# A change to a kernel

A Trainium2 kernel in raw Bass. Each change is traced through the code before it is run; then its result is given, and at the end why.

## The inputs

The reference program's inputs, by name, type and shape:

~~~text
x: float32 [3125, 64]
src: int32 [53125]
dst: int32 [53125]
edge_attr_8: float32 [53125, 8]
L0_gnn_Wq: float32 [64, 64]
L0_gnn_bq: float32 [64]
L0_gnn_Wk: float32 [64, 64]
L0_gnn_bk: float32 [64]
L0_gnn_Wv: float32 [64, 64]
L0_gnn_bv: float32 [64]
L0_gnn_Wo: float32 [64, 64]
L0_gnn_bo: float32 [64]
L1_gnn_W_P_w: float32 [64, 128]
L1_gnn_W_P_b: float32 [128]
L1_gnn_W_pos: float32 [1, 128]
L1_gnn_qT: float32 [2, 128, 128]
L1_gnn_kT: float32 [2, 128, 128]
L1_gnn_vT: float32 [2, 128, 128]
L1_gnn_ln_scale: float32 [2, 128]
L1_gnn_ln_bias: float32 [2, 128]
L1_gnn_inv_w: float32 [128, 64]
L1_gnn_inv_b: float32 [64]
~~~

## The kernel

This version passes the check below. Parts that the changes do not touch are left out, as marked.

~~~python
# ... lines 1 to 3 stand in the diff
P = 128
N = 3125
E = 53125
D0, H0 = 64, 8
DM, H1 = 128, 4
LAYERS = 2
NB = -(-N // P)
NPAD = NB * P
TG = 4
SLOTS = 4
RING = 10
HI = 32
W0P = 2 + H0
VW0 = 96
PB = 512 // VW0
NP = -(-NB // PB)
BIG = 1.0e38
CB = 4
EC = -(-E // P)
TAIL = E - (EC - 1) * P
# ... lines 24 to 30 stand in the diff
FAR = -1000
CLAMPED = "the vector engine clamps the block numbers to the last block"
PC = EC // 4
STEPS = 3
# ... lines 35 to 45 stand in the diff
    per, first = 4 * (2 * NB + 1) // STEPS // 4, 4 * NG // 4
    at = lambda n: min(CG, max(0, (n - per) * CG // (first - per - 3)))
    return range(at(g), at(g + 1))
assert turned_groups(NG - 1).stop == CG
assert all(m // (PC // EG) < (g + 1) * STEPS // (2 * NB + 1) for g in range(NG) for m in turned_groups(g))
def build(nc, x, src, dst, edge_attr, wq, bq, wk, bk, wv, bv, wo, bo, wp, wpb, wpos, qT, kT, vT,
          ln_scale, ln_bias, inv_w, inv_b, out):
    f32, i32, f16, bf16 = mybir.dt.float32, mybir.dt.int32, mybir.dt.float16, mybir.dt.bfloat16
    ALU = mybir.AluOpType
    ACT = mybir.ActivationFunctionType
    AX = mybir.AxisListType
    ds = bass.ds
    ctx = ExitStack()
    with ctx:
        def sb(name, shape, dt=f32):
# ... lines 61 to 63 left out
        def sem(name):
            return ctx.enter_context(nc.semaphore(name))
        def sems(name, n):
            return [sem(f"{name}{k}") for k in range(n)]
        sorted_d = dram("sorted_d", [P * T, W0P])
        segT0_d = dram("segT0_d", [T, P], bf16)
        segT1_d = dram("segT1_d", [T, P], bf16)
        kv0_d = dram("kv0_d", [NPAD, 2 * D0])
        kv1_d = [dram(f"kv1_{l}_d", [NPAD, 2 * DM]) for l in range(LAYERS)]
        ident = sb("ident", [P, P])
        ident16 = sb("ident16", [P, P], f16)
# ... lines 75 to 77 left out
        after = sb("after", [P, P])
        iota = sb("iota", [P, P])
        iota16 = sb("iota16", [P, P], f16)
        ones16 = sb("ones16", [P, P], f16)
        node = sb("node", [P, 1])
        S0 = sb("S0", [P, T, W0P])
        rows0 = sb("rows0", [P, EC], i32)
# ... lines 85 to 89 left out
        span0 = sb("span0", [1, HI], i32)
        lane1 = sb("lane1", [P, EC], f16)
        low1 = sb("low1", [P, EC], f16)
        high1 = sb("high1", [P, EC], f16)
        back1 = sb("back1", [P, EC])
# ... lines 95 to 98 left out
        def taker(tensor, taken):
            at = [taken]
            def take(*shape, dt=f32):
                size = 1
                for n in shape:
                    size *= n
                words = size if dt in (f32, i32) else -(-size // 2)
                ap = tensor[:, at[0]:at[0] + words]
                at[0] += words
                if dt is not f32:
                    ap = ap.bitcast(dt)[:, 0:size]
                if len(shape) == 2:
                    ap = ap.rearrange("p (a b) -> p a b", a=shape[0])
                if len(shape) == 3:
                    ap = ap.rearrange("p (a b c) -> p a b c", a=shape[0], b=shape[1])
                return ap
            return take
        take = taker(arena, 18944)
        src1, dst1 = take(EC, dt=i32), take(EC, dt=i32)
        digit_i = take(EC, dt=i32)
        khi, klo = take(EC, dt=f16), take(EC, dt=f16)
        keyc = take(EC)
# ... lines 121 to 137 stand in the diff
        ge0 = take(T)[0:HI]
        step0 = take(NP - 1, T)[32:33]
        attr = work[:, P:P + EC * H0].rearrange("p (a b) -> p a b", a=EC)
        kvst = attr.rearrange("p a b -> p (a b)")[:, 0:NB * 2 * D0].rearrange("p (a b) -> p a b", a=NB)
        take = taker(arena, 0)
        hs_early, sq_early = take(NB, D0), take(NB, D0)
        take = taker(arena, FREE * TG * D0)
        blk_f = take(EC, dt=f16)
        tot1, cnt1, end1, base1, ge1 = take(NB), take(NB), take(NB), take(NB), take(T)[0:NB]
        cnt1_i = take(NB, dt=i32)
        sel1, endp1 = take(NB)[0:NB], take(2)[0:NB, 0:1]
        word_i = take(EC, dt=i32)
        A1 = take(NB, EC, dt=f16)
        M1 = take(NB, PC)
        place1 = take(EC, dt=i32)
        place_f = take(EC)
# ... lines 154 to 157 left out
        take = taker(arena, 0)
        emb = take(NB, DM)
        res = take(NB, DM)
        embT = take(2, CB * P)
        dev = take(2, CB, DM)
# ... lines 163 to 166 left out
        take = taker(work, 0)
# ... lines 168 to 171 left out
        take = taker(work, 2 * TG * P)
        bwd = take(H0 + 1, T + 2)
        bwd_flat = bwd.rearrange("p a b -> p (a b)")
        take = taker(work, 2 * TG * P + 4 * BC * P // 2 + 2 * TG * DM)
        vw0 = take(2, TG, VW0)
        take = taker(work, 2 * TG * P + 4 * BC * P // 2 + 2 * TG * DM)
        lanes = take(2 * INV, EG, P, dt=f16)
# ... lines 179 to 195 left out
        hT = kv_flat[0:D0 + 2, 0:NPAD]
        near = SLOTS * TG * 2 * D0
        kv_near = kv_flat[:, 0:near].rearrange("p (a b c) -> p a b c", a=SLOTS, b=TG)
        take = taker(kv_flat, near)
        stairs = take(INV, EG, T, dt=f16)
# ... lines 201 to 205 left out
        take = taker(chunks, 0)
# ... lines 207 to 216 left out
        PS = ctx.enter_context(nc.psum_tensor("PS", [P, 8 * 512], f32))
        banks = [PS[:, n * 512:(n + 1) * 512] for n in range(8)]
# ... lines 219 to 226 left out
        s_oh = sem("s_oh")
        s_ohu = sem("s_ohu")
        s_scan = sem("s_scan")
        s_tiles = sem("s_tiles")
        s_starts = sem("s_starts")
        s_seed = sem("s_seed")
        s_look0 = sem("s_look0")
        s_ge0 = sem("s_ge0")
        s_blk0 = sem("s_blk0")
        s_span = sem("s_span")
        s_at = sem("s_at")
        s_ats = sem("s_ats")
        s_diag = sem("s_diag")
        s_bc = sem("s_bc")
        s_look = sem("s_look")
        s_first = sem("s_first")
        s_h = sem("s_h")
        s_hs = sem("s_hs")
        s_more = sem("s_more")
        s_row = sem("s_row")
        s_pay = sem("s_pay")
        s_paya = sem("s_paya")
        s_sc0 = sem("s_sc0")
# ... lines 250 to 255 stand in the diff
        s_scan1 = sem("s_scan1")
        s_place1 = sem("s_place1")
        s_ge1 = sem("s_ge1")
        s_blk1 = sem("s_blk1")
        s_row1 = sem("s_row1")
        s_lane1 = sem("s_lane1")
        s_stair = sem("s_stair")
        s_turn1 = sem("s_turn1")
        s_x = sem("s_x")
        s_w = sem("s_w")
        s_zero = sem("s_zero")
        s_var = sem("s_var")
        s_std = sem("s_std")
        s_hn = sem("s_hn")
# ... lines 270 to 327 left out
        s_yT = sem("s_yT")
        s_fin = sem("s_fin")
        s_add = sem("s_add")
        s_kv0 = sems("s_kv0_", SLOTS)
        s_kv1 = sems("s_kv1_", RING)
        s_segb0 = sems("s_segb0_", 4)
        s_segb1 = sems("s_segb1_", 4)
        vcount = [0]
        def vstep(ins):
            vcount[0] += 1
            ins.then_inc(s_v, 1)
            nc.vector.wait_ge(s_v, vcount[0])
        def since(eng, semaphore, value):
            if value > 0:
# ... lines 342 to 350 stand in the diff
        COUNTS, BEFORE = banks[7][:, 0:NB], banks[7][:, 32:32 + NB]
        BLOCKS1 = banks[7][:, 0:T]
        def loads_sync(sp):
            most = (EC - 1) * P
            sp.wait_ge(s_tail, 1)
            for to, at in ((src1, src), (dst1, dst)):
                sp.dma_start(to[:, 0:EC - 1], at[0:most].rearrange("(p t) -> p t", p=P)).then_inc(s_ends, 16)
                sp.dma_start(to[0:TAIL, EC - 1:EC], at[most:E].rearrange("(p t) -> p t", t=1)
                             ).then_inc(s_ends, 16)
            load_x(sp)
            sp.dma_start(attr[:, 0:EC - 1, :], edge_attr[0:most].rearrange("(p t) h -> p t h", p=P)
                         ).then_inc(s_attr, 16)
            sp.dma_start(attr[0:TAIL, EC - 1, :], edge_attr[most:E]).then_inc(s_attr, 16)
            load_weights(sp)
            sp.wait_ge(s_pat, 1)
            sp.dma_start(sorted_d.rearrange("(p t) w -> p t w", p=P), S0[:, :, :]).then_inc(s_fill, 16)
# ... lines 367 to 381 stand in the diff
            vstep(nc.vector.tensor_copy(khi, digit_i))
            vstep(nc.vector.tensor_scalar(digit_i, dst1, P - 1, None, ALU.bitwise_and))
            vstep(nc.vector.tensor_copy(klo, digit_i))
            nc.vector.tensor_scalar(keyc, dst1, -2048.0, None, ALU.add).then_inc(s_key, 1)
        def payload_vector(dve):
            dve.wait_ge(s_key, 1)
            dve.wait_ge(s_fill, 16)
            nc.vector.tensor_scalar(S0[:, 0:EC, 0:1], dst1.unsqueeze(2), 1.0, None, ALU.add)
            nc.vector.tensor_copy(S0[:, 0:EC, 1:2].bitcast(i32), src1.unsqueeze(2)).then_inc(s_pay, 1)
        def sort_vector(dve):
            for g in range(NEG):
                since(dve, s_ohu, g - 1)
                onehots(g, g % 2)
            payload_vector(dve)
            dve.wait_ge(s_ohu, NEG)
            vstep(nc.vector.tensor_copy(cnt, H))
            vstep(nc.vector.tensor_tensor_scan(incl, ones[0:HI, :], cnt, 0.0, ALU.mult, ALU.add))
            nc.vector.tensor_tensor(seed, incl, cnt, ALU.subtract).then_inc(s_seed, 1)
            vstep(nc.vector.tensor_scalar(tiles_i, incl[:, P - 1:P], float(P - 1), None, ALU.add))
            vstep(nc.vector.tensor_scalar(tiles_i, tiles_i, 7, None, ALU.logical_shift_right))
# ... lines 402 to 417 stand in the diff
                    onehots(g + 1, 1 - b)
                for j in range(EG):
                    c = g * EG + j
                    u, k = c // 2, c % 2
                    if k == 0:
                        since(dve, s_first, u - 1)
                        dve.wait_ge(s_bc, u + 1)
                    nc.vector.scalar_tensor_tensor(
                        scr[:, u % 2, k, 0:(k + 1) * P], KEYS[u % 2][:, 0:(k + 1) * P], keyc[:, c:c + 1],
                        ones_below[:, (1 - k) * P:2 * P], ALU.is_equal, ALU.mult,
                        accum_out=rank[:, s, j:j + 1])
# ... lines 429 to 457 stand in the diff
            vstep(nc.vector.tensor_scalar(blk_bc, BLOCKS0, float(NB - 1), None, ALU.min))
            nc.vector.tensor_copy(blk0, blk_bc[0:1, :])
            for k in range(NP - 1):
                done = nc.vector.tensor_scalar(step0[:, k, :], blk_bc[32:33, :], float(PB * (k + 1)), float(512 - PB * VW0),
                                               ALU.is_ge, ALU.mult)
            vstep(done)
            for k in range(1, NP - 1):
                vstep(nc.vector.tensor_tensor(step0[:, 0, :], step0[:, 0, :], step0[:, k, :], ALU.add))
            vstep(nc.vector.scalar_tensor_tensor(off0, blk_bc[32:33, :], float(VW0), step0[:, 0, :], ALU.mult,
                                                 ALU.add))
            nc.vector.tensor_copy(span0[:, :], SPAN).then_inc(s_span, 1)
            vstep(nc.vector.tensor_scalar(blk_bc, blk_bc, float(P), 1.0, ALU.mult, ALU.add))
        def sort_tensor(pe):
            nc.tensor.matmul(H, zeros16[:, 0:HI], zeros16, start=True, stop=True, skip_group_check=True)
            def count(b, j):
                return nc.tensor.matmul(H, A16[:, b, j, :], B16[:, b, j, :], start=False,
                                        stop=True, skip_group_check=True)
            for g in range(NEG):
                pe.wait_ge(s_oh, g + 1)
# ... lines 477 to 480 left out
            nc.tensor.matmul(H, ident[0:HI, 0:HI], seed, start=True, stop=True,
                             skip_group_check=True).then_inc(s_h, 1)
            pe.wait_ge(s_tiles, 1)
            nc.tensor.matmul(STARTS, above[0:HI, 0:HI], tiles_f, start=True, stop=True).then_inc(s_starts, 1)
            def transposes(g, b):
                pe.wait_ge(s_oh, NEG + g + 1)
                since(pe, s_ats, g)
                for j in range(EG):
                    done = nc.tensor.transpose(ATP[:, j, :], A16[:, b, j, :], ident16[:, :])
                done.then_inc(s_at, 1)
            pe.wait_ge(s_look0, 1)
            nc.tensor.matmul(SPAN, look[:, 1:2], ident[0:HI, 0:HI], start=True, stop=True)
            pe.wait_ge(s_ge0, 1)
            nc.tensor.matmul(BLOCKS0, ones[0:HI, :], ge0, start=True, stop=True).then_inc(s_blk0, 1)
# ... lines 495 to 504 stand in the diff
                    pe.wait_ge(s_hs, u + 1)
                    count(b, 2 * k)
# ... lines 507 to 526 stand in the diff
            nc.scalar.copy(S0[:, 0:EC - 1, 2:W0P], attr[:, 0:EC - 1, :])
            nc.scalar.copy(S0[0:TAIL, EC - 1, 2:W0P], attr[0:TAIL, EC - 1, :]).then_inc(s_paya, 1)
            act.wait_ge(s_paya, 1)
        def sort_scalar(act):
            act.wait_ge(s_key, 1)
            def diagonals(u):
                for c in (2 * u, 2 * u + 1):
                    done = nc.scalar.activation(diag[:, c % (2 * EG), :], ident16[:, :], ACT.Copy,
                                                scale=keyc[:, c:c + 1])
# ... lines 536 to 546 stand in the diff
            transposed(0, 0)
# ... lines 548 to 564 stand in the diff
                    in_=S0[0:n, c, :], in_offset=None).then_inc(s_sc0, 16)
        def scatters_gpsimd(gp):
            gp.wait_ge(s_fill, 16)
            gp.wait_ge(s_pay, 1)
            gp.wait_ge(s_paya, 1)
            for q in range(NQ):
                scatter0_gpsimd(gp, q)
        def group_vector(dve):
            vstep(nc.vector.tensor_scalar(word_i, src1, 7, None, ALU.logical_shift_right))
            vstep(nc.vector.tensor_copy(blk_f, word_i))
            vstep(nc.vector.tensor_scalar(word_i, src1, P - 1, None, ALU.bitwise_and))
            vstep(nc.vector.scalar_tensor_tensor(place_f, dst1, float(P), word_i, ALU.mult, ALU.add))
            vstep(nc.vector.tensor_scalar(back1[:, :], src1, float(NPAD), None, ALU.is_lt))
            vstep(nc.vector.scalar_tensor_tensor(place1, place_f, 1.0, back1[:, :], ALU.add, ALU.mult))
            vstep(nc.vector.tensor_scalar(word_i, place1, LOW - 1, None, ALU.bitwise_and))
# ... lines 580 to 583 left out
            for b in range(NB):
                done = nc.vector.tensor_scalar(A1[:, b, :], blk_f, float(b), None, ALU.is_equal, ALU.add,
# ... lines 586 to 588 left out
            vstep(nc.vector.tensor_scalar(cnt1_i, COUNTS, float(P - 1), None, ALU.add))
# ... lines 590 to 592 left out
            vstep(nc.vector.tensor_tensor(base1, end1, cnt1, ALU.subtract))
            vstep(nc.vector.scalar_tensor_tensor(base1, base1, float(P), BEFORE, ALU.mult, ALU.add))
# ... lines 595 to 599 left out
            vstep(nc.vector.tensor_scalar(blk1, BLOCKS1[64:65, :], float(NB - 1), None, ALU.min))
        def group_step(dve, k, n):
            cols = slice(k * PC, (k + 1) * PC)
            if n < NB:
                if n == 0:
                    since(dve, s_row1, k)
                    if k == 0:
                        dve.wait_ge(s_tot1, 1)
                nc.vector.tensor_tensor_scan(M1[:, n, :], ones1, A1[:, n, cols], base1[:, n:n + 1],
                                             ALU.mult, ALU.add).then_inc(s_scan1, 1)
            elif n < 2 * NB:
# ... lines 611 to 614 left out
                nc.vector.tensor_tensor(M1[:, b, :], M1[:, b, :], A1[:, b, cols], ALU.mult).then_inc(s_place1, 1)
            else:
                dve.wait_ge(s_place1, (k + 1) * NB)
                vstep(nc.vector.tensor_reduce(place_f[:, cols], M1.rearrange("p b t -> p t b"), AX.X, ALU.add))
                vstep(nc.vector.tensor_copy(place1[:, cols], place_f[:, cols]))
                vstep(nc.vector.tensor_scalar(digit1, place1[:, cols], 7, None, ALU.logical_shift_right))
                nc.vector.tensor_scalar(back1[:, cols], digit1, -1.0, 0.5, ALU.mult, ALU.add)
                vstep(nc.vector.tensor_scalar(word_i[:, cols], place1[:, cols], P - 1, None, ALU.bitwise_and))
                nc.vector.tensor_copy(lane1[:, cols], word_i[:, cols]).then_inc(s_row1, 1)
                dve.wait_ge(s_row1, k + 1)
        def lanes_vector(dve, m):
            s = 2 * (m % INV)
            since(dve, s_turn1, m - INV + 1)
            for j in range(EG):
                c = m * EG + j
                for n, word in enumerate((low1, high1)):
                    done = nc.vector.tensor_scalar(lanes[:, s + n, j, :], iota16[:, :], lane1[:, c:c + 1],
                                                   word[:, c:c + 1], ALU.is_equal, ALU.mult)
            done.then_inc(s_lane1, 1)
        def stairs_scalar(act, m):
            act.wait_ge(s_row1, m * EG // PC + 1)
            since(act, s_turn1, m - INV + 1)
# ... lines 637 to 641 left out
        def turn_tensor(pe, m):
# ... lines 643 to 645 left out
            for j in range(EG):
                c = m * EG + j
                for n in range(2):
                    done = nc.tensor.matmul(STAIRS[n], lanes[:, s + n, j, :], stairs[:, m % INV, j, :], start=c == 0,
                                            stop=c == EC - 1)
            done.then_inc(s_turn1, 1)
        def turned_vector(dve):
# ... lines 653 to 661 left out
            for n in range(2):
                nc.vector.tensor_tensor(words[n][:, 0:1], sums[n][:, 0:1], sums[n][:, T - 1:T], ALU.add)
                done = nc.vector.tensor_tensor(words[n][:, 1:T], sums[n][:, 1:T], sums[n][:, 0:T - 1], ALU.subtract)
            vstep(done)
            vstep(nc.vector.scalar_tensor_tensor(word, words[1], float(LOW), words[0], ALU.mult, ALU.add))
            vstep(nc.vector.tensor_scalar(none, word, 0.0, float(FAR), ALU.is_equal, ALU.mult))
            vstep(nc.vector.tensor_scalar(word, word, 0.5, -1.0, ALU.mult, ALU.add))
            vstep(nc.vector.tensor_scalar(word_n, word, 0.0, None, ALU.max))
            vstep(nc.vector.tensor_scalar(S1[:, :, 0:1], word_n.unsqueeze(2), P - 1, None, ALU.bitwise_and))
            vstep(nc.vector.tensor_tensor(S1[:, :, 0:1], S1[:, :, 0:1], none.unsqueeze(2), ALU.add))
            nc.vector.tensor_scalar(S1[:, :, 1:2], word_n.unsqueeze(2), 7, None,
# ... lines 673 to 686 left out
        def constants_gpsimd(gp):
            kw = dict(allow_small_or_imprecise_dtypes=True)
            nc.gpsimd.memset(src1[:, EC - 1:EC], NPAD)
            nc.gpsimd.memset(dst1[:, EC - 1:EC], NPAD).then_inc(s_tail, 1)
# ... lines 691 to 693 left out
            nc.gpsimd.iota(iota16[:, :], [[1, P]], base=0, channel_multiplier=0, **kw)
            nc.gpsimd.iota(iota_t, [[1, T]], base=0, channel_multiplier=0, **kw).then_inc(s_const, 1)
            nc.gpsimd.memset(eps[:, :], 1e-6).then_inc(s_zero, 1)
            gstep(nc.gpsimd.memset(S0[:, :, :], 0.0))
            nc.gpsimd.memset(S0[:, :, 0:1], float(FAR)).then_inc(s_pat, 1)
        def constants_vector(dve):
# ... lines 700 to 703 left out
            nc.vector.tensor_scalar(ident[:, :], diff, 0.0, None, ALU.is_equal)
            nc.vector.tensor_scalar(ident16[:, :], diff, 0.0, None, ALU.is_equal)
            nc.vector.tensor_scalar(below[:, :], diff, 0.0, None, ALU.is_lt)
            nc.vector.tensor_scalar(after[:, :], diff, 1.0, None, ALU.is_equal)
            nc.vector.tensor_scalar(node[:, :], diff[:, 0:1], -1.0, None, ALU.mult)
            nc.vector.tensor_scalar(above[:, :], diff, 0.0, None, ALU.is_gt).then_inc(s_mask, 1)
            dve.wait_ge(s_mask, 1)
        def load_weights(sp):
# ... lines 712 to 716 left out
            for n, (m, v) in enumerate(((wq, bq), (wk, bk), (wv, bv))):
# ... lines 718 to 724 left out
            for l in range(LAYERS):
                for n, m in enumerate((qT, kT, vT)):
# ... lines 727 to 734 left out
        def load_x(sp):
# ... lines 736 to 738 left out
            sp.dma_start(xs[0:N - full, NB - 1, :], x[full:N]).then_inc(s_x, 16)
        def norm_vector(dve, n, dev_h, dev_sq):
# ... lines 741 to 744 left out
            vstep(nc.vector.tensor_tensor(dev_h, xs[:, :, :],
                                          mean[:, :].unsqueeze(2).to_broadcast([P, NB, D0]), ALU.subtract))
# ... lines 747 to 750 left out
            vstep(nc.vector.reciprocal(var[:, :], var[:, :]))
            vstep(nc.vector.tensor_tensor(dev_h, dev_h,
                                          var[:, :].unsqueeze(2).to_broadcast([P, NB, D0]), ALU.mult))
# ... lines 754 to 757 left out
        def turned_scalar(act, n):
            for c, own in OWN:
                act.wait_ge(s_tp, n * C + c + 1)
                nc.scalar.copy(hT[0:D0, c * CB * P:(own[-1] + 1) * P],
                               banks[c][0:D0, 0:len(own) * P]).then_inc(s_ts, 1)
        def turned_tensor(pe, n, rows_h):
            pe.wait_ge(s_hn, n + 1)
            for c, own in OWN:
                for b in own:
                    done = nc.tensor.transpose(banks[c][0:D0, (b % CB) * P:(b % CB + 1) * P], rows_h[:, b, :],
# ... lines 768 to 770 left out
        def project0_tensor(pe):
            pe.wait_ge(s_w, wcount[0])
            for b in range(NB):
                since(pe, s_pjs, b - 3)
                nc.tensor.matmul(banks[b % 4][:, 0:3 * D0], hT[0:D0 + 1, b * P:(b + 1) * P], W0[:, :], start=True,
                                 stop=True).then_inc(s_pj, 1)
        def project0_scalar(act):
            for b in range(NB):
                act.wait_ge(s_pj, b + 1)
                nc.scalar.copy(q0[:, b, :], banks[b % 4][:, 0:D0])
                nc.scalar.copy(kvst[:, b, :], banks[b % 4][:, D0:3 * D0]).then_inc(s_pjs, 1)
        def tables0_sync(sp):
            for c, own in OWN:
                sp.wait_ge(s_pjs, own[-1] + 1)
                sp.dma_start(kv0_d[own[0] * P:(own[-1] + 1) * P].rearrange("(b p) c -> p b c", p=P),
# ... lines 786 to 793 stand in the diff
                    t = g * TG + j
                    gp.indirect_dma_start(
                        out=kv_near[:, g % SLOTS, j, :], out_offset=None, in_=kv0_d,
# ... lines 797 to 802 stand in the diff
            dve.wait_ge(s_seg0, 1)
            vstep(nc.vector.tensor_tensor(gate0[:, 1:T], nodes[:, 1:T], nodes[:, 0:T - 1], ALU.is_equal))
            nc.vector.memset(gate0[:, 0:1], -BIG)
            nc.vector.memset(gate0[:, T:T + 1], -BIG)
            nc.vector.tensor_scalar(gate0[:, 1:T], gate0[:, 1:T], 2 * BIG, -BIG, ALU.mult, ALU.add).then_inc(s_gate, 1)
            dve.wait_ge(s_t0, 1)
            nc.vector.tensor_copy(segT, banks[7][0:T // 4, :].rearrange("p (a e) -> p a e", a=4)).then_inc(s_t0s, 1)
        def seg_tensor(pe, seg, ready, turned):
            pe.wait_ge(ready, 1)
            n = T // 4
            for a in range(4):
                done = nc.tensor.transpose(banks[7][0:n, a * P:(a + 1) * P], seg[:, a * n:(a + 1) * n],
                                           ident[:, :])
            done.then_inc(turned, 1)
# ... lines 817 to 820 left out
        def spread0_sync(sp):
            for u in range(T // BC):
                since(sp, s_RT0, (u - 3) * (BC // TG))
                sp.dma_start(segb[:, u % 4, :], segT0_d[u * BC:(u + 1) * BC, :].rearrange("t e -> (t e)")
                             .partition_broadcast(P)).then_inc(s_segb0[u % 4], 16)
        def a_vector(dve):
            def one_hot_t(g):
                u = g // (BC // TG)
                dve.wait_ge(s_segb0[u % 4], 16 * (u // 4 + 1))
                since(dve, s_qe0, g - 1)
                at = (g % (BC // TG)) * TG * P
                nc.vector.tensor_scalar(RT[:, g % 2, :], segb[:, u % 4, at:at + TG * P], node[:, 0:1], None,
                                        ALU.is_equal).then_inc(s_RT0, 1)
# ... lines 834 to 836 left out
            for g in range(NG):
# ... lines 838 to 841 left out
                since(dve, s_red0, g - 1)
# ... lines 843 to 846 left out
                since(dve, s_lg0, g - 1)
# ... lines 848 to 851 left out
                at = S0[:, g * TG:(g + 1) * TG, 2:W0P]
                nc.vector.scalar_tensor_tensor(
                    at, red[:, g % 2, :].rearrange("p (j h) -> p j h", j=TG), (D0 // H0) ** -0.5, at,
# ... lines 855 to 859 left out
        def load_tensor(table, g, most):
# ... lines 861 to 864 left out
        def a_tensor(pe):
            table = q0[:, :, :].rearrange("p b c -> p (b c)")
            for g in range(NG):
                blocks = load_tensor(blk0, g, NB - 1)
                pe.wait_ge(s_RT0, g + 1)
                since(pe, s_prod0, g - 1)
                for j in range(TG):
                    done = nc.tensor.matmul(banks[g % 2][:, j * D0:(j + 1) * D0], RT[:, g % 2, j * P:(j + 1) * P],
                                            table[:, ds(blocks[j] * D0, D0)], start=True, stop=True)
# ... lines 874 to 878 left out
        def a_scalar(act):
            for g in range(NG):
                act.wait_ge(s_kv0[g % SLOTS], 16 * TG * (g // SLOTS + 1))
                nc.scalar.copy(values[:, g * TG:(g + 1) * TG, :], kv_near[:, g % SLOTS, :, D0:2 * D0]).then_inc(s_vc, 1)
                for m in turned_groups(g):
                    stairs_scalar(act, m)
        LGT = S0[:, :, 2:W0P].rearrange("p t h -> p h t")
# ... lines 886 to 897 left out
        def max_vector(dve):
# ... lines 899 to 904 left out
            nodes = S0[:, :, 0:1].rearrange("p t w -> p w t")
# ... lines 906 to 915 left out
            vstep(nc.vector.tensor_tensor(whole, chunk_f[:, H0, :], chunk_b[:, H0, :], ALU.is_equal))
            vstep(nc.vector.tensor_scalar(whole, whole, 2 * BIG, -BIG, ALU.mult, ALU.add))
            nc.vector.tensor_copy(whole_h, whole.unsqueeze(1).to_broadcast([P, H0, NB]))
            dve.wait_ge(s_line, 1)
            vstep(nc.vector.tensor_tensor(meets, chunk_b[:, H0, :], banks[6][:, 0:NB], ALU.is_equal))
            vstep(nc.vector.tensor_scalar(meets, meets, 2 * BIG, -BIG, ALU.mult, ALU.add))
            nc.vector.tensor_copy(meets_h, meets.unsqueeze(1).to_broadcast([P, H0, NB])).then_inc(s_link, 1)
# ... lines 923 to 943 left out
            for b in range(NB):
                at = fwd[:, 0:H0, ds(places0[b] + 1, 1)]
                vstep(nc.vector.tensor_tensor(at, at, into[:, 0, :, b:b + 1], ALU.max))
                at = bwd[:, 0:H0, ds(places0[b + 1], 1)]
                vstep(nc.vector.tensor_tensor(at, at, into[:, 1, :, b:b + 1], ALU.max))
# ... lines 949 to 951 left out
            nc.vector.tensor_tensor(LGT, LGT, fwd[:, 0:H0, 1:T + 1], ALU.subtract).then_inc(s_shift, 1)
        def max_tensor(pe):
# ... lines 954 to 956 left out
            def turn(bank, pair):
                for n, rows_h in enumerate(pair):
# ... lines 959 to 972 left out
        def max_scalar(act):
            for n in range(2):
                act.wait_ge(s_turn, n + 1)
                nc.scalar.copy(lines[:, 2 * n:2 * n + 2, :, :],
# ... lines 977 to 979 left out
            at = S0[:, :, 2:W0P]
            nc.scalar.activation(at, at, ACT.Exp).then_inc(s_ex, 1)
            act.wait_ge(s_ex, 1)
        def b_vector(dve):
            dve.wait_ge(s_ex, 1)
            vstep(nc.vector.memset(vw0[:, :, :, D0 + H0:VW0], 0.0))
            for g in range(NG):
                since(dve, s_sum0, g - SLOTS + 1)
                for j in range(TG):
                    t = g * TG + j
                    done = nc.vector.tensor_scalar(R[:, g % SLOTS, j, :], iota[:, :], seg0[:, t:t + 1], None,
                                                   ALU.is_equal)
                done.then_inc(s_R0, 1)
                since(dve, s_sum0, g - 1)
                nc.vector.tensor_tensor(
                    vw0[:, g % 2, :, 0:D0].rearrange("p j (h d) -> p j h d", h=H0),
                    values[:, g * TG:(g + 1) * TG, :].rearrange("p j (h d) -> p j h d", h=H0),
                    S0[:, g * TG:(g + 1) * TG, 2:W0P].unsqueeze(3).to_broadcast([P, TG, H0, D0 // H0]),
                    ALU.mult).then_inc(s_vw0, 1)
        def b_scalar(act):
            for g in range(NG):
                since(act, s_sum0, g - 1)
                nc.scalar.copy(vw0[:, g % 2, :, D0:D0 + H0], S0[:, g * TG:(g + 1) * TG, 2:W0P]).then_inc(s_wb, 1)
# ... lines 1003 to 1015 left out
        def out0_vector(dve):
# ... lines 1017 to 1022 left out
            vstep(nc.vector.reciprocal(flat, flat))
            for sums, lo, hi in PARTS:
                done = nc.vector.tensor_tensor(
                    hs[:, lo:hi, :].rearrange("p b (h d) -> p b h d", h=H0),
                    sums[:, :, 0:D0].rearrange("p b (h d) -> p b h d", h=H0),
                    rden[:, lo:hi, :].unsqueeze(3).to_broadcast([P, hi - lo, H0, D0 // H0]), ALU.mult)
# ... lines 1029 to 1064 left out
        def embed_tensor(pe):
            for c, own in OWN:
                w = len(own) * P
                lo = c * CB * P
                since(pe, s_eTs, c - 1)
                nc.tensor.matmul(banks[c % 2][:, 0:w], Wp[:, :], hT[:, lo:lo + w], start=True,
                                 stop=True).then_inc(s_eT, 1)
                since(pe, s_en, c - 1)
                for b in own:
                    done = nc.tensor.matmul(banks[2 + c % 2][:, (b % CB) * DM:(b % CB + 1) * DM],
# ... lines 1075 to 1077 left out
        def project1_tensor(pe, l, c, own):
            pe.wait_ge(s_eTs, l * C + c + 1)
            for b in own:
                n = l * NB + b
                since(pe, s_qkv, n - 1)
                nc.tensor.matmul(banks[6 + n % 2][:, 0:3 * DM],
                                 embT[:, c % 2, (b % CB) * P:(b % CB + 1) * P],
                                 W1[:, l, :, :].rearrange("p a n -> p (a n)"), start=True,
                                 stop=True).then_inc(s_pq, 1)
        def project1_scalar(act, l, c, own):
            for b in own:
                n = l * NB + b
                act.wait_ge(s_pq, n + 1)
                nc.scalar.copy(qkv[:, b, :], banks[6 + n % 2][:, 0:3 * DM]).then_inc(s_qkv, 1)
        def embed_scalar(act):
            for c, own in OWN:
# ... lines 1094 to 1097 left out
                nc.scalar.copy(embT[:, c % 2, 0:w], banks[c % 2][:, 0:w]).then_inc(s_eTs, 1)
# ... lines 1099 to 1114 left out
        def gather1_gpsimd(gp, l):
            if l == 0:
                gp.wait_ge(s_S1, 1)
            gp.wait_ge(s_tab1, 16 * C * (l + 1))
            for g in range(NG):
                n = l * NG + g
                s = n % RING
                since(gp, s_vw1, n - RING + 1)
                for j in range(TG):
                    t = g * TG + j
                    gp.indirect_dma_start(
                        out=ring[s][:, j, :], out_offset=None, in_=kv1_d[l],
                        in_offset=bass.IndirectOffsetOnAxis(ap=S1[:, t, 1:2], axis=0)).then_inc(s_kv1[s], 16)
        def c_vector(dve, l):
            def one_hot_t(g):
# ... lines 1130 to 1133 left out
                since(dve, s_qe1, n - 1)
                at = (g % (BC // TG)) * TG * P
                nc.vector.tensor_scalar(RT[:, g % 2, :], segb[:, (n // (BC // TG)) % 4, at:at + TG * P],
                                        node[:, 0:1], None, ALU.is_equal).then_inc(s_RT1, 1)
            def logits(g):
# ... lines 1139 to 1146 left out
                since(dve, s_exp1, n - 1)
# ... lines 1148 to 1153 left out
            def weigh(g):
# ... lines 1155 to 1157 left out
                since(dve, s_sum1, n - 2)
                nc.vector.tensor_tensor(
                    vw[:, n % 3, :, :].rearrange("p j (h d) -> p j h d", h=H1),
                    ring[s][:, :, DM:2 * DM].rearrange("p j (h d) -> p j h d", h=H1),
                    wts[:, n % 3, :, :].unsqueeze(3).to_broadcast([P, TG, H1, DM // H1]),
# ... lines 1163 to 1171 left out
        def c_scalar(act, l):
            def one_hot(g):
                n = l * NG + g
                s = n % SLOTS
                since(act, s_sum1, n - SLOTS + 1)
# ... lines 1177 to 1187 left out
            for g in range(NG):
# ... lines 1189 to 1192 left out
                since(act, s_sum1, n - 2)
                nc.scalar.activation(wts[:, n % 3, :, :].rearrange("p j h -> p (j h)"),
                                     red[:, g % 2, 0:TG * H1], ACT.Exp).then_inc(s_exp1, 1)
        def c_tensor(pe, l):
            blocks = [None] * 3
            def load(g):
                _, blocks[g % 3] = nc.values_load_multi_w_load_instructions(
                    blk1[:, g * TG:(g + 1) * TG], min_val=0, max_val=NB - 1, engines=[mybir.EngineType.PE],
                    skip_runtime_bounds_check_because=CLAMPED)
            def expand(g):
                n = l * NG + g
                pe.wait_ge(s_RT1, n + 1)
                since(pe, s_prod1, n)
                table = qkv.rearrange("p b c -> p (b c)")
                for j in range(TG):
                    done = nc.tensor.matmul(banks[7][:, j * DM:(j + 1) * DM], RT[:, g % 2, j * P:(j + 1) * P],
                                            table[:, ds(blocks[g % 3][j] * (3 * DM), DM)], start=True, stop=True)
                done.then_inc(s_qe1, 1)
            def sums(g):
# ... lines 1212 to 1215 left out
                for j in range(TG):
                    nc.tensor.matmul(PS[:, ds(blocks[g % 3][j] * DM, DM)], R[:, s, j, :], vw[:, n % 3, j, :],
                                     start=False, stop=True, skip_group_check=True)
                    done = nc.tensor.matmul(PS[:, ds(blocks[g % 3][j] * H1 + NB * DM, H1)], R[:, s, j, :],
# ... lines 1220 to 1230 left out
        def post_vector(dve, l):
            last = l == LAYERS - 1
            def residual(i, c, own):
                lo, hi = own[0], own[-1] + 1
                nc.vector.tensor_tensor(
                    res[:, lo:hi, :].rearrange("p b (h d) -> p b h d", h=H1),
                    NUM[:, lo:hi, :].rearrange("p b (h d) -> p b h d", h=H1),
                    rden1_h[:, lo:hi, :].unsqueeze(3).to_broadcast([P, hi - lo, H1, DM // H1]),
# ... lines 1239 to 1243 left out
                vstep(nc.vector.tensor_tensor(res[:, lo:hi, :], res[:, lo:hi, :],
                                              mean[:, lo:hi].unsqueeze(2).to_broadcast([P, hi - lo, DM]),
                                              ALU.subtract))
# ... lines 1247 to 1250 left out
            def norm(i, c, own):
                lo, hi = own[0], own[-1] + 1
                dve.wait_ge(s_std1, l * C + i + 1)
                vstep(nc.vector.reciprocal(var[:, lo:hi], var[:, lo:hi]))
                nc.vector.tensor_tensor(res[:, lo:hi, :], res[:, lo:hi, :],
                                        var[:, lo:hi].unsqueeze(2).to_broadcast([P, hi - lo, DM]),
# ... lines 1257 to 1265 left out
            vstep(nc.vector.reciprocal(rden1, rden1))
            for t in range(C + 2):
                for lag, fn in enumerate((residual, norm, output)):
                    if 0 <= t - lag < C and (last or fn is not output):
                        fn(t - lag, *FIRST[t - lag])
            if not last:
                for c, own in OWN:
# ... lines 1273 to 1275 left out
                    vstep(nc.vector.tensor_tensor(emb[:, lo:hi, :], res[:, lo:hi, :],
                                                  lns_bc[:, :].unsqueeze(1).to_broadcast(to), ALU.mult))
                    vstep(nc.vector.tensor_tensor(emb[:, lo:hi, :], emb[:, lo:hi, :],
                                                  lnb_bc[:, :].unsqueeze(1).to_broadcast(to), ALU.add))
        def post_scalar(act, l):
# ... lines 1281 to 1285 left out
            def features(i, c, own):
# ... lines 1287 to 1296 left out
                if l < LAYERS - 1:
                    before = sum(len(FIRST[m][1]) for m in range(i))
                    for m, b in enumerate(own):
                        n = (l + 1) * NB + before + m
                        act.wait_ge(s_pq, n + 1)
                        nc.scalar.copy(qkv[:, b, :], banks[6 + n % 2][:, 0:3 * DM]).then_inc(s_qkv, 1)
# ... lines 1303 to 1307 left out
        def post_tensor(pe, l):
            for i, (c, own) in enumerate(FIRST):
                pe.wait_ge(s_y, l * C + i + 1)
                pe.wait_ge(s_num, l * C + i + 1)
                for b in own:
                    done = nc.tensor.transpose(banks[c][:, (b % CB) * P:(b % CB + 1) * P], res[:, b, :],
# ... lines 1314 to 1316 left out
                if l < LAYERS - 1:
                    before = sum(len(FIRST[m][1]) for m in range(i))
                    for m, b in enumerate(own):
                        n = (l + 1) * NB + before + m
                        since(pe, s_qkv, n - 1)
                        nc.tensor.matmul(banks[6 + n % 2][:, 0:3 * DM],
                                         embT[:, i % 2, (b % CB) * P:(b % CB + 1) * P],
                                         W1[:, l + 1, :, :].rearrange("p a n -> p (a n)"), start=True,
                                         stop=True).then_inc(s_pq, 1)
                else:
                    since(pe, s_add, i - 1)
                    for b in own:
                        done = nc.tensor.matmul(banks[6 + i % 2][:, (b % CB) * D0:(b % CB + 1) * D0],
                                                embT[:, i % 2, (b % CB) * P:(b % CB + 1) * P], invw[:, :],
# ... lines 1331 to 1334 left out
        def _(sp):
# ... lines 1336 to 1346 left out
            for i, (c, own) in enumerate(FIRST):
                sp.wait_ge(s_add, i + 1)
                lo, hi = own[0] * P, min((own[-1] + 1) * P, N)
# ... lines 1350 to 1356 left out
        def _(gp):
            constants_gpsimd(gp)
            scatters_gpsimd(gp)
            gather0_gpsimd(gp)
            for l in range(LAYERS):
                gather1_gpsimd(gp, l)
        @block.vector
        def _(dve):
# ... lines 1365 to 1377 left out
            nc.vector.tensor_tensor(xs[:, :, :], xs[:, :, :], invb[:, :].unsqueeze(1).to_broadcast([P, NB, D0]),
# ... lines 1379 to 1429 left out
def kernel(**inputs):
    import numpy as _np
    import concourse.bacc as _bacc
    from concourse import mybir as _mybir
    from concourse.bass_utils import run_bass_kernel_spmd as _run
# ... lines 1435 to 1440 left out
    args.append(nc.dram_tensor("out_0_dram", (N, D0), _mybir.dt.from_np(_np.dtype("float32")),
# ... lines 1442 to 1445 left out
~~~

## The check

Each version is built for the chip and then run in the instruction-level simulator with its race detector on. The run must end, and the outputs must be finite and agree with the reference within bounds. A version can fail by a data race, a semaphore race, a deadlock, NaN or inf, wrong values, a read of memory that it has not written, or a refusal by the build. The simulator fills memory that was never written with NaN and refuses most reads of bytes that still belong to an earlier tile.

## Change 1, to the kernel above

~~~diff
--- before.py
+++ after.py
@@ -1,3 +1,4 @@
+import itertools
 from contextlib import ExitStack
 import concourse.bass as bass
 from concourse import mybir
@@ -24,7 +25,9 @@
 EG = 4
 NEG = EC // EG
 QUAD = 4
-NQ = NEG // QUAD
+SIZES = [1, 3] + [QUAD] * 24 + [3, 1]
+ENDS = list(itertools.accumulate(SIZES))
+NQ = len(SIZES)
 T = 440
 NG = T // TG
 BC = 8
@@ -35,11 +38,12 @@
 CG = EC // EG
 INV = 2
 FREE = 68
+HEAD = 8
 LOW = 2048
 C = -(-NB // CB)
 OWN = [(c, range(c * CB, min(c * CB + CB, NB))) for c in range(C)]
 FIRST = [OWN[C - 1]] + OWN[:C - 1]
-assert NB % CB == 1 and N % P and EC % (EG * QUAD) == 0 and NPAD - N < P
+assert NB % CB == 1 and N % P and ENDS[-1] == NEG and NPAD - N < P
 assert T * P + P > E + NB * (P - 1) and T % BC == 0 and BC % TG == 0
 assert EC % 4 == 0 and PC % EG == 0 and T * (LOW - 1) < 1 << 24 and NPAD * P < LOW * LOW and T <= 512
 def turned_groups(g):
@@ -121,17 +125,16 @@
         A16 = take(2, EG, HI, dt=f16)
         B16 = take(2, EG, P, dt=f16)
         AT = take(2, EG, P)[0:HI]
-        AT16 = take(2, EG, P, dt=f16)[0:HI]
         diag = take(2 * EG, P, dt=f16)
         zeros16 = take(P, dt=f16)
-        Hs = take(2, P)[0:HI]
+        Hs = take(2, P + 2)[0:HI]
+        more = take(2 * QUAD * EG * 2).rearrange("p (q c k) -> p q c k", q=2, k=2)
         scr, scr2 = take(2, 2, 2 * P), take(2, 2, P)
         rank, first = take(QUAD, EG), take(QUAD, EG)
         place, ratio, lane, over = (take(QUAD * EG) for _ in range(4))
         lane_i = take(QUAD * EG, dt=i32)
         cnt, incl, seed = take(P)[0:HI], take(P)[0:HI], take(P)[0:HI]
         look = take(4)[0:HI]
-        look16 = take(2, dt=f16)[0:HI]
         per_lane = take(QUAD * EG)
         tiles_i = take(2, dt=i32)[0:HI, 0:1]
         tiles_f, ends0 = (take(1)[0:HI] for _ in range(2))
@@ -250,6 +253,7 @@
         s_pat = sem("s_pat")
         s_fill = sem("s_fill")
         s_S = sem("s_S")
+        s_head = sem("s_head")
         s_seg0 = sem("s_seg0")
         s_tot1 = sem("s_tot1")
         s_cnt1 = sem("s_cnt1")
@@ -342,9 +346,8 @@
                 eng.wait_ge(semaphore, value)
         H = banks[0][0:HI, 0:P]
         KEYS = [banks[2 + n][:, 0:2 * P] for n in range(2)]
-        LOOK = [banks[4 + n][:, 0:2 * P] for n in range(2)]
+        LOOK = [banks[4 + n][:, 0:2 * (P + 2)].rearrange("p (j e) -> p j e", j=2) for n in range(2)]
         ATP = banks[6].bitcast(f16)[0:HI, 0:EG * P].rearrange("p (j e) -> p j e", j=EG)
-        MORE = [banks[n][:, 0:QUAD * EG * 2].rearrange("p (c k) -> p c k", k=2) for n in (1, 7)]
         STARTS = banks[7][0:HI, 0:1]
         BLOCKS0 = banks[7][:, 0:T]
         SPAN = banks[6][0:1, 0:HI]
@@ -367,15 +370,18 @@
         def sorted_sync(sp):
             sp.wait_ge(s_sc0, 16 * EC)
             sp.wait_ge(s_tab0, 16 * C)
-            sp.dma_start(S0[:, :, :], sorted_d.rearrange("(p t) w -> p t w", p=P)).then_inc(s_S, 16)
+            rows = sorted_d.rearrange("(p t) w -> p t w", p=P)
+            sp.dma_start(S0[:, 0:HEAD * TG, :], rows[:, 0:HEAD * TG, :]).then_inc(s_head, 16)
+            sp.dma_start(S0[:, HEAD * TG:T, :], rows[:, HEAD * TG:T, :]).then_inc(s_S, 16)
         iota_h = iota16[:, 0:HI].unsqueeze(1).to_broadcast([P, EG, HI])
-        iota_l = iota16[:, :].unsqueeze(1).to_broadcast([P, EG, P])
         def onehots(g, b):
             cols = slice(g * EG, g * EG + EG)
             nc.vector.tensor_tensor(A16[:, b, :, :], iota_h, khi[:, cols].unsqueeze(2).to_broadcast([P, EG, HI]),
                                     ALU.is_equal)
-            nc.vector.tensor_tensor(B16[:, b, :, :], iota_l, klo[:, cols].unsqueeze(2).to_broadcast([P, EG, P]),
-                                    ALU.is_equal).then_inc(s_oh, 1)
+            for j in range(EG):
+                done = nc.vector.tensor_scalar(B16[:, b, j, :], iota16[:, :], klo[:, g * EG + j:g * EG + j + 1], None,
+                                               ALU.is_equal)
+            done.then_inc(s_oh, 1)
         def keys_vector(dve):
             dve.wait_ge(s_ends, 64)
             vstep(nc.vector.tensor_scalar(digit_i, dst1, 7, None, ALU.logical_shift_right))
@@ -402,16 +408,19 @@
             nc.vector.tensor_copy(tiles_f, tiles_i).then_inc(s_tiles, 1)
             onehots(0, 0)
             dve.wait_ge(s_tiles, 1)
-            nc.vector.tensor_scalar(look16[:, 0:1], tiles_f, 1.0, None, ALU.max)
+            for n in range(2):
+                nc.vector.tensor_scalar(Hs[:, n, P:P + 1], tiles_f, 1.0, None, ALU.max)
             dve.wait_ge(s_starts, 1)
-            nc.vector.tensor_copy(look16[:, 1:2], STARTS)
+            for n in range(2):
+                nc.vector.tensor_copy(Hs[:, n, P + 1:P + 2], STARTS)
             vstep(nc.vector.tensor_copy(look[:, 1:2], STARTS))
             nc.vector.tensor_tensor(ends0, look[:, 1:2], tiles_f, ALU.add).then_inc(s_look0, 1)
             dve.wait_ge(s_look0, 1)
             nc.vector.tensor_scalar(ge0, iota_t[0:HI, :], ends0, None, ALU.is_ge).then_inc(s_ge0, 1)
             tables0_vector(dve)
             for g in range(NEG):
-                b, q, s = g % 2, g // QUAD, g % QUAD
+                q = next(n for n, end in enumerate(ENDS) if g < end)
+                b, s = g % 2, g - ENDS[q] + SIZES[q]
                 if g + 1 < NEG:
                     dve.wait_ge(s_h, g * (EG // 2) + 1)
                     since(dve, s_first, g * (EG // 2))
@@ -429,29 +438,30 @@
                     if k == 0:
                         dve.wait_ge(s_look, u + 1)
                     done = nc.vector.scalar_tensor_tensor(
-                        scr2[:, u % 2, k, :], LOOK[u % 2][:, k * P:(k + 1) * P], 1.0, B16[:, b, j, :], ALU.mult, ALU.mult,
+                        scr2[:, u % 2, k, :], LOOK[u % 2][:, k, 0:P], 1.0, B16[:, b, j, :], ALU.mult, ALU.mult,
                         accum_out=first[:, s, j:j + 1])
                     if k == 1:
                         done.then_inc(s_first, 1)
-                if s == QUAD - 1:
+                if g + 1 == ENDS[q]:
                     rows_vector(dve, q)
         def rows_vector(dve, q):
-            more = MORE[q % 2]
-            dve.wait_ge(s_first, (q + 1) * QUAD * EG // 2)
-            dve.wait_ge(s_more, q + 1)
-            vstep(nc.vector.tensor_tensor(place, rank.rearrange("p a b -> p (a b)"),
-                                          first.rearrange("p a b -> p (a b)"), ALU.add))
-            vstep(nc.vector.reciprocal(per_lane, more[:, :, 0]))
-            vstep(nc.vector.scalar_tensor_tensor(ratio, place, 0.5, per_lane, ALU.add, ALU.mult))
-            vstep(nc.vector.tensor_copy(lane_i, ratio))
-            vstep(nc.vector.tensor_copy(lane, lane_i))
-            vstep(nc.vector.tensor_tensor(over, lane, ratio, ALU.is_gt))
-            vstep(nc.vector.tensor_tensor(lane, lane, over, ALU.subtract))
-            vstep(nc.vector.scalar_tensor_tensor(over, lane, 1.0, more[:, :, 0], ALU.mult, ALU.mult))
-            vstep(nc.vector.scalar_tensor_tensor(lane, lane, float(T), over, ALU.mult, ALU.subtract))
-            vstep(nc.vector.tensor_tensor(lane, lane, more[:, :, 1], ALU.add))
-            nc.vector.tensor_tensor(rows0[:, q * QUAD * EG:(q + 1) * QUAD * EG], lane, place,
-                                    ALU.add).then_inc(s_row, 1)
+            n, last = SIZES[q] * EG, ENDS[q] * EG
+            counts, starts = more[:, q % 2, 0:n, 0], more[:, q % 2, 0:n, 1]
+            at, share, ln, ov, recip = place[:, 0:n], ratio[:, 0:n], lane[:, 0:n], over[:, 0:n], per_lane[:, 0:n]
+            dve.wait_ge(s_first, last // 2)
+            dve.wait_ge(s_more, last // 2)
+            vstep(nc.vector.tensor_tensor(at, rank.rearrange("p a b -> p (a b)")[:, 0:n],
+                                          first.rearrange("p a b -> p (a b)")[:, 0:n], ALU.add))
+            vstep(nc.vector.reciprocal(recip, counts))
+            vstep(nc.vector.scalar_tensor_tensor(share, at, 0.5, recip, ALU.add, ALU.mult))
+            vstep(nc.vector.tensor_copy(lane_i[:, 0:n], share))
+            vstep(nc.vector.tensor_copy(ln, lane_i[:, 0:n]))
+            vstep(nc.vector.tensor_tensor(ov, ln, share, ALU.is_gt))
+            vstep(nc.vector.tensor_tensor(ln, ln, ov, ALU.subtract))
+            vstep(nc.vector.scalar_tensor_tensor(ov, ln, 1.0, counts, ALU.mult, ALU.mult))
+            vstep(nc.vector.scalar_tensor_tensor(ln, ln, float(T), ov, ALU.mult, ALU.subtract))
+            vstep(nc.vector.tensor_tensor(ln, ln, starts, ALU.add))
+            nc.vector.tensor_tensor(rows0[:, last - n:last], ln, at, ALU.add).then_inc(s_row, 1)
             dve.wait_ge(s_row, q + 1)
         def tables0_vector(dve):
             dve.wait_ge(s_blk0, 1)
@@ -495,10 +505,8 @@
             pe.wait_ge(s_span, 1)
             transposes(0, 0)
             for g in range(NEG):
-                b, q, s = g % 2, g // QUAD, g % QUAD
+                b = g % 2
                 pe.wait_ge(s_ats, g + 1)
-                if s == 0:
-                    since(pe, s_row, q - 1)
                 for k in range(EG // 2):
                     u = g * (EG // 2) + k
                     n = u % 2
@@ -507,20 +515,16 @@
                     count(b, 2 * k + 1).then_inc(s_h, 1)
                     pe.wait_ge(s_diag, u + 1)
                     since(pe, s_first, u - 1)
+                    since(pe, s_more, u - 1)
                     at = (2 * u) % (2 * EG)
                     nc.tensor.matmul(KEYS[n], ones16[:, :], diag[:, at:at + 2, :].rearrange("p a e -> p (a e)"),
                                      start=True, stop=True).then_inc(s_bc, 1)
                     for j in range(2):
-                        done = nc.tensor.matmul(LOOK[n][:, j * P:(j + 1) * P], AT[:, b, 2 * k + j, :], Hs[:, n, :],
+                        done = nc.tensor.matmul(LOOK[n][:, j, :], AT[:, b, 2 * k + j, :], Hs[:, n, :],
                                                 start=True, stop=True)
                     done.then_inc(s_look, 1)
-                    for j in range(2 * k, 2 * k + 2):
-                        more = nc.tensor.matmul(MORE[q % 2][:, s * EG + j, :], AT16[:, b, j, :], look16[:, 0:2],
-                                                start=True, stop=True)
                     if g + 1 < NEG and k == 0:
                         transposes(g + 1, 1 - b)
-                if s == QUAD - 1:
-                    more.then_inc(s_more, 1)
         def payload_scalar(act):
             act.wait_ge(s_attr, 32)
             act.wait_ge(s_fill, 16)
@@ -536,11 +540,16 @@
                 done.then_inc(s_diag, 1)
             def transposed(g, b):
                 act.wait_ge(s_at, g + 1)
-                nc.scalar.copy(AT16[:, b, :, :], ATP)
                 nc.scalar.copy(AT[:, b, :, :], ATP).then_inc(s_ats, 1)
             def table(n, slot):
                 act.wait_ge(s_h, n)
-                nc.scalar.copy(Hs[:, slot, :], H).then_inc(s_hs, 1)
+                nc.scalar.copy(Hs[:, slot, 0:P], H).then_inc(s_hs, 1)
+            def blocks(u):
+                q = next(n for n, end in enumerate(ENDS) if 2 * u < end * EG)
+                c = 2 * u - (ENDS[q] - SIZES[q]) * EG
+                act.wait_ge(s_look, u + 1)
+                since(act, s_row, q - 1)
+                nc.scalar.copy(more[:, q % 2, c:c + 2, :], LOOK[u % 2][:, :, P:P + 2]).then_inc(s_more, 1)
             for u in range(EG // 2):
                 diagonals(u)
             table(1, 0)
@@ -548,17 +557,19 @@
             for g in range(NEG):
                 for k in range(EG // 2):
                     u = g * (EG // 2) + k
+                    if u > 0:
+                        blocks(u - 1)
                     if u + 1 < EC // 2:
-                        since(act, s_look, u)
                         table(u + 2, (u + 1) % 2)
                     if g + 1 < NEG:
                         since(act, s_bc, u - 1)
                         diagonals(u + EG // 2)
                 if g + 1 < NEG:
                     transposed(g + 1, 1 - g % 2)
+            blocks(EC // 2 - 1)
         def scatter0_gpsimd(gp, q):
             gp.wait_ge(s_row, q + 1)
-            for c in range(q * QUAD * EG, (q + 1) * QUAD * EG):
+            for c in range((ENDS[q] - SIZES[q]) * EG, ENDS[q] * EG):
                 n = P if c < EC - 1 else TAIL
                 gp.indirect_dma_start(
                     out=sorted_d, out_offset=bass.IndirectOffsetOnAxis(ap=rows0[0:n, c:c + 1], axis=0),
@@ -786,8 +797,10 @@
                              kvst[:, own[0]:own[-1] + 1, :]).then_inc(s_tab0, 16)
         def gather0_gpsimd(gp):
             gp.wait_ge(s_tab0, 16 * C)
-            gp.wait_ge(s_S, 16)
+            gp.wait_ge(s_head, 16)
             for g in range(NG):
+                if g == HEAD:
+                    gp.wait_ge(s_S, 16)
                 since(gp, s_prod0, g - SLOTS + 1)
                 since(gp, s_vc, g - SLOTS + 1)
                 for j in range(TG):
@@ -797,6 +810,7 @@
                         in_offset=bass.IndirectOffsetOnAxis(ap=S0[:, t, 1:2].bitcast(i32), axis=0)
                     ).then_inc(s_kv0[g % SLOTS], 16)
         def seg0_vector(dve):
+            dve.wait_ge(s_head, 16)
             dve.wait_ge(s_S, 16)
             nodes = S0[:, :, 0:1].rearrange("p t w -> p (t w)")
             nc.vector.tensor_tensor(seg0[:, :], nodes, blk_bc, ALU.subtract).then_inc(s_seg0, 1)
~~~

### Trace

1. Hunks in order.
 - An `itertools` import.
 - `SIZES`, `ENDS` and `NQ` replace uniform quads, `HEAD = 8` appears, and an assert changes.
 - Arena: `AT16` and `look16` go, `Hs` widens to P + 2, `more` is new.
 - New semaphore `s_head`.
 - `LOOK` (banks 4, 5) becomes [P, 2, 130]; `MORE` (banks 1, 7) goes.
 - `sorted_sync` splits its load in two; `onehots` builds B16 with four `tensor_scalar`.
 - `sort_vector` writes columns P and P + 1 of `Hs`; `rows_vector` handles variable lengths.
 - PE drops the MORE matmuls and the `s_row` wait, and waits on `s_more` per unit.
 - ACT gains `blocks`.
 - Scatter ranges follow `ENDS`; `gather0_gpsimd` and `seg0_vector` wait on `s_head`.

2. Constants. EC = ceil(53125/128) = 416, NEG = 104. SIZES sums to 1 + 3 + 96 + 3 + 1 = 104, so the assert holds and NQ = 28. ENDS runs 1, 4, 8, ..., 100, 103, 104. The scatter ranges 0–3, 4–15, 16–31, ..., 400–411, 412–415 cover each column once, so `16 * EC` on `s_sc0` is still reached exactly. Column 415 keeps `TAIL`.

3. Space and shapes. AT16 freed 512 words and look16 one; Hs adds 4 and `more` adds 64, so the arena shrinks. `take(2 * QUAD * EG * 2)` is 64 words, giving q = 2, c = 16, k = 2. `LOOK` needs 260 fp32 of the 512 in a bank. Each matmul output is 130 contiguous columns. Both matmuls of a unit start with `start=True`; the PSUM page of the Trainium skill says this clears bits, not data, and nothing accumulates there.

4. Is every byte of `Hs` written before the first LOOK matmul? ACT's `table` writes `Hs[:, slot, 0:P]`. Vector writes columns P and P + 1 for n = 0 and 1, after its `s_tiles` and `s_starts` waits. Then comes `vstep(nc.vector.tensor_copy(look[:, 1:2], STARTS))`, and `ends0` increments `s_look0`. PE runs `pe.wait_ge(s_look0, 1)` before the loop. The in-order vector queue puts the four column writes ahead of that increment. ACT's slices end at P, so the two writers never overlap.

5. Operand meaning. AT is the one-hot digit per edge in fp32, so LOOK column 128 selects max(tiles, 1) and column 129 selects STARTS for that edge. These are small integers, and only one term of each sum is nonzero. `counts` is index 0 and `starts` index 1 of `more`, the same order the old MORE had. Padding edges with digit 25 get a divisor of at least 1.

6. B16: `tensor_scalar(..., iota16, klo[:, c:c+1], None, is_equal)` has an f16 [P, 1] scalar. The skill's VectorE page allows a pointer scalar at its own 2-byte dtype, converted on load. Values up to 127 are exact. One `s_oh` increment per group remains, on the last of the four.

7. `Hs` reuse. The old `since(act, s_look, u)` guarded `table(u + 2, (u + 1) % 2)`, whose slot was read by LOOK unit u - 1. Now `blocks(u - 1)` comes first and waits `s_look >= u`. At u = 0 slot 1 has no reader. At u = 1 `blocks(0)` waits for 1, then slot 0 is rewritten. The guard survives, and the last table runs at u = 206.

8. LOOK reuse. PE at unit u writes bank 4 + u % 2, last used by unit u - 2. `since(pe, s_first, u - 1)` means vector finished u - 2, and `since(pe, s_more, u - 1)` means `blocks(u - 2)` finished. Both readers are covered.

9. `more` reuse. `blocks(u)` for quad q waits `since(act, s_row, q - 1)`, meaning rows(q - 2), the previous user of that half, is complete. For u = 8: 16 < ENDS[2] * 4 = 32, so q = 2, c = 0, waiting for 1. For u = 205: 410 < 412, so q = 26. For u = 206: q = 27, c = 0, waiting for 26. `rows_vector` waits `s_more >= last // 2`; q = 0 gives 2 units, q = 27 gives 208, which the final `blocks(207)` supplies.

10. Can the new chain deadlock? Start: ACT does `table(1, 0)` and `transposed(0, 0)`. PE unit 0 counts (`s_h` = 2), makes LOOK 0, then transposes group 1 once vector has built `onehots(1, 1)` at the top of its g = 0. ACT: u = 0 `table(2)`; u = 1 `blocks(0)`, `table(3)` needing `s_h` 3 from PE unit 1; then `transposed(1)`; at u = 2 `blocks(1)` needs `s_look` 2. Vector's rows(0) at the end of g = 0 needs `s_more` 2, which that supplies.
 PE unit 2 may stall in `transposes(2, 0)` until vector leaves rows(0), but `blocks(1)` depends only on PE unit 1. In general rows at the end of group g need `blocks(2g + 1)`, which depends on PE unit 2g + 1, on `transposed(g + 1)`, and on a row two quads earlier. Group g + 1's one-hots precede rows on vector. No cycle: at the end, rows(26) after g = 102 needs `blocks(205)`, issued at u = 206 after `transposed(103)`.

11. Per-quad indices. `s = g - ENDS[q] + SIZES[q]`: g = 0 gives 0; g = 1, 2, 3 give 0, 1, 2; g = 50 (q = 13, end 52) gives 2; g = 103 gives 0. `rows0[:, last - n:last]` is 0:4, 4:16, and finally 412:416, matching the scatters, which wait `s_row >= q + 1`. Only the first n entries of `rank` and `first` are read, all written in this quad.

12. Vector and ACT now both read one LOOK bank after the same `s_look`, with no order between them. Is it a failure? They touch columns 0–127 and 128–129 of each half, and both are reads, so no bytes can differ by order. The PSUM page, however, warns that a ScalarE read against a VectorE read on one bank and quadrant raises `PSUM_COLLISION` on silicon. The check is a simulator run with a race detector; the skill does not say whether it flags two reads. This stays as the residual risk.

13. S0 split. Both loads follow `s_sc0 >= 16 * EC`, so no scatter still reads S0. Gathers g = 0..7 read tiles 0–31, exactly `HEAD * TG`, after `s_head`; g = 8 waits `s_S` before tile 32. Separate semaphores mean neither load's engine completions can stand in for the other's. `seg0_vector` waits for both. Gathers may now precede the tail's arrival, but kv_near overlays `hT`, whose PE readers ended before the `s_tab0` both versions require. Omitted lines that may wait on `s_S` are not visible.

14. Later arena tenants. `group_vector`'s A1 overlays AT, Hs and more. If it follows the sort (the main vector block is left out), the last `rows_vector` has waited for all LOOK units and all `blocks`, so PE and ACT have finished there.

15. Weighing. Counts, slots and waits agree at first, middle and last trips. The riskiest new access is ACT's read of LOOK into `more`; reuse is closed by `since(pe, s_more, u - 1)` and `since(act, s_row, q - 1)`. The only open matter is the unordered pair of reads on one bank, which alters no data. A pass is expected, with a bank conflict as the leading alternative.

Verdict before the run: it passes the check (chance of passing: 77 in 100).

### Result

The version failed with a data race.

~~~text
PsumBankConflict: PSUM bank conflict (core 0): Activation READ(PS) and the earlier DVE READ(PS) both use PSUM bank 4, partitions 0-31, and nothing orders them: the earlier instruction is DVE instruction #575 and engine Activation is only synchronized with DVE instructions through #565.
Prior Instruction I-6865 : DVE TensorScalarPtr out=[dt.float32@arena_set+24740:[[28416, 128], [1, 128]], dt.float32@arena_set+25141:[[28416, 128], [1, 1]]] in=[dt.float32@PS_set+2178:[[4096, 128], [1, 128]], 1, dt.float16@arena_set+42432:[[56832, 128], [1, 128]]] op0=AluOpType.mult reverse0=False op1=AluOpType.mult reverse1=False apply_transpose=False is_tensor_scalar_addr=False is_scalar_tensor_tensor=True is_tensor_tensor_scan=False negate_second_output=False  update:S[s_first]++1
Current Instruction I-17480 : ACT TensorCopy wait:S[s_look]>=1 out=[dt.float32@arena_set+23524:[[28416, 128], [1, 4]]] in=[dt.float32@PS_set+2176:[[4096, 128], [130, 2], [1, 2]]]  update:S[s_more]++1
~~~

## Trying a fix

Step 12 found it. `blocks(0)`, released by `s_look>=1`, reads bank 4 from PS+2176, while DVE #575 reads PS+2178, the second half, and then raises `s_first`. Activation is synchronized only through DVE #565. The copy needs `s_first` at `u + 1`; waiting there leaves vector free of ACT.

~~~diff
--- before.py
+++ after.py
@@ -549,4 +549,5 @@
                 c = 2 * u - (ENDS[q] - SIZES[q]) * EG
                 act.wait_ge(s_look, u + 1)
+                act.wait_ge(s_first, u + 1)
                 since(act, s_row, q - 1)
                 nc.scalar.copy(more[:, q % 2, c:c + 2, :], LOOK[u % 2][:, :, P:P + 2]).then_inc(s_more, 1)
~~~

The vector reads of unit u now precede the ACT copy, and the matmul of unit u + 2 already waits for `s_more` at u + 1 before vector returns to that bank. Deadlock is the new risk, but vector unit u needs only tables and diagonals issued before `blocks(u)`, and `rows_vector` waits after its own `s_first` increments. The first fault may still hide one in the split S0 load or in left-out lines. Chance of passing: 85 in 100.

The patched version passed the check.

The run confirms that the added wait on `s_first` orders the copy behind both vector reads; it cures the fault, though not run on a chip. It gives up the overlap of copy and reads. "leaves vector free of ACT" is false: `rows_vector` waits for `s_more`, as does PE before `s_look`. "needs only tables and diagonals" is false too: PE also waits for `transposed` (`s_ats`) and earlier `blocks`, all issued before `blocks(u)`.

## Why change 1 failed

The rule, from the message and the Trainium skill's PSUM page, goes by bank and 32-partition quadrant, reads against reads included; disjoint columns do not help. Before the change the two columns came through `MORE`, read by DVE alone, so `LOOK` had one reader. Where the reads overlap on a chip, the page reports `PSUM_COLLISION` and mostly wrong data.

The trace in hindsight. Step 12 found the exact pair but kept it only as a residual risk. It argued that both are reads of different columns, "so no bytes can differ by order", in the same step that cited the warning on ScalarE and VectorE reads. The page says that colliding readers mostly get wrong data, disjoint columns included, so the inference was false, and step 15's "alters no data" repeats it. Step 12 also left open whether the simulator flags two reads: the result shows that it does. Step 8's "Both readers are covered" holds only against PE's rewrite.

In `blocks`, `since(act, s_row, q - 1)` could not stand in for the missing order: it covers an earlier quad only, and for q = 0 and 1 waits for nothing. The patched version keeps the slots, ranges and counts recounted in steps 2, 9 and 11.

To carry over. When a change gives a PSUM bank a second accessing engine, check that the two engines' accesses to each bank and 32-partition quadrant are ordered, reads against reads and disjoint columns included; a shared wait on the producer does not order its consumers.
